# A change to a kernel

A Trainium2 kernel in raw Bass. Each change is traced through the code before it is run; then its result is given, and at the end why.

## The inputs

From the reference program:

~~~python
kernel_name = 'mk_sandwich_d1_jaxref_r8_4d51bd'
~~~

The reference program's inputs, by name, type and shape:

~~~text
L0_attn_x: float32 [4, 512, 128]
L0_attn_Wq: float32 [128, 128]
L0_attn_Wk: float32 [128, 128]
L0_attn_Wv: float32 [128, 128]
L0_attn_Wo: float32 [128, 128]
L0_ffn_w_ln1: float32 [128]
L0_ffn_Wq: float32 [128, 1024]
L0_ffn_Wkva: float32 [128, 48]
L0_ffn_Wkvb: float32 [16, 512]
L0_ffn_Wo: float32 [1024, 128]
L0_ffn_w_ln2: float32 [128]
L0_ffn_Wgate: float32 [128, 8]
L0_ffn_expert_bias: float32 [8]
L0_ffn_Wg: float32 [8, 128, 64]
L0_ffn_Wu: float32 [8, 128, 64]
L0_ffn_Wd: float32 [8, 64, 128]
L0_ffn_sWg: float32 [1, 128, 64]
L0_ffn_sWu: float32 [1, 128, 64]
L0_ffn_sWd: float32 [1, 64, 128]
~~~

## The kernel

This version passes the check below. Parts that the changes do not touch are left out, as marked.

~~~python
from contextlib import ExitStack
import concourse.bass as bass
from concourse import mybir
F32 = mybir.dt.float32
F32R = mybir.dt.float32r
BF16 = mybir.dt.bfloat16
ALU = mybir.AluOpType
ACT = mybir.ActivationFunctionType
AX = mybir.AxisListType
P = 128
B, T, C = 4, 512, 128
NT = T // P
H = 16
G, HG = 4, 4
D1 = C // H
NOPE, ROPE, LAT = 32, 32, 16
D2 = NOPE + ROPE
DK2 = LAT + ROPE
E, I = 8, 64
EPS = 1e-5
MROW = 96
TWO_ONES = 1.0 + 0x3F80 / 2.0 ** 23
NEG = -1e30
FILLS = 11
VALUES_AT = ((0, 1), (1, 0), (1, 2), (2, 0))
UNITS = 10
PHASES = ((1, 0), (1, 1), (1, 2), (2, 0), (1, 3), (2, 1), (2, 2), (2, 3))
NG = G * len(PHASES)
LAYER = [PHASES[n // G][0] for n in range(NG)]
SEQ = [PHASES[n // G][1] for n in range(NG)]
MSTEPS = [sum(4 if LAYER[m] == 1 else 2 for m in range(n)) for n in range(NG + 1)]
def first_group(layer, b):
    return G * PHASES.index((layer, b))
def beside():
    def prep1(b, at):
        names = ("ln1", "ln1n", "x1T", "q1", "k1", "parts1", "parts1b", "store1")
        return [(*slot, name, b, 0) for slot, name in zip((*at, at[-1]), names)]
    def row(b, *stages):
        out = []
        for (n, h), name, part in stages:
            out.append((n, h, name, b, part))
            if name in ("o1y", "lnb", "route"):
                out.append((*divmod(HG * n + h + 1, HG), name + "2", b, part))
        return out
# ... lines 45 to 54 stand in the diff
    plan += [(pre, 0, name, 0, 0) for name in ("ln1", "ln1n", "consts", "x1T", "q1", "k1", "parts1", "parts1b", "v1",
                                                 "v1c", "store1")]
    plan += [(pre, 0, "load1", 0, g) for g in range(G)]
    plan += [(pre, 0, name, 1, 0) for name in ("ln1", "ln1n", "x1T", "q1", "k1")]
    plan += row(1, ((-2, 0), "v1", 0), ((-2, 0), "parts1", 0), ((-2, 2), "parts1b", 0), ((-2, 3), "store1", 0),
                ((4, 2), "v1c", 0))
    plan += [(1 + g, 0, "load1", 1, g) for g in range(G)]
    plan += row(0, ((0, 2), "wprod", 0), ((0, 3), "wturn", 0))
    plan += [(part // HG, part % HG, "clear2", 0, part) for part in range(G + 1)]
    plan += prep1(2, ((1, 1), (1, 2), (1, 3), (2, 1), (2, 2), (2, 3), (3, 1)))
    plan += row(2, ((4, 3), "v1", 0), ((8, 2), "v1c", 0))
    plan += [(5 + g, 0, "load1", 2, g) for g in range(G)]
    plan += row(0, ((5, 0), "o1T", 0), ((5, 1), "o1y", 0), ((6, 0), "lna", 0), ((6, 2), "lna2", 0), ((7, 0), "lnb", 0),
                ((7, 1), "x2T", 0), ((7, 2), "kst", 0), ((7, 2), "latv", 0), ((7, 3), "qabs", 0), ((7, 3), "kst2", 0),
                ((8, 0), "qabs", 1), ((8, 0), "ropeA", 0), ((8, 1), "ropeB", 0), ((8, 1), "ropeA", 1),
                ((8, 2), "ropeB", 1), ((8, 2), "ropeA", 2), ((8, 3), "ropeB", 2), ((8, 3), "ropeA", 3),
                ((9, 0), "ropeB", 3), ((9, 1), "load2", 0), ((9, 3), "load2", 1), ((10, 2), "load2", 2),
                ((11, 2), "load2", 3))
    plan += prep1(3, ((9, 1), (9, 2), (9, 3), (10, 0), (10, 1), (10, 3), (11, 0)))
    plan += row(3, ((10, 2), "v1", 0), ((12, 2), "v1c", 0))
    plan += [(12, g, "load1", 3, g) for g in range(G)]
    plan += row(1, ((9, 1), "o1T", 0), ((9, 3), "o1y", 0), ((10, 2), "lna", 0), ((11, 0), "lna2", 0), ((11, 2), "lnb", 0),
                ((12, 0), "x2T", 0), ((12, 1), "kst", 0), ((12, 1), "latv", 0), ((12, 2), "qabs", 0),
                ((12, 3), "qabs", 1), ((12, 3), "kst2", 0), ((13, 0), "ropeA", 0), ((13, 1), "ropeB", 0),
                ((13, 1), "ropeA", 1), ((13, 2), "ropeB", 1), ((13, 2), "ropeA", 2), ((13, 3), "ropeB", 2),
                ((13, 3), "ropeA", 3), ((14, 0), "ropeB", 3), ((16, 3), "load2", 0), ((17, 0), "load2", 1),
                ((17, 1), "load2", 2), ((17, 2), "load2", 3))
    plan += row(2, ((13, 0), "o1T", 0), ((13, 1), "o1y", 0), ((14, 0), "lna", 0), ((14, 2), "lna2", 0), ((15, 0), "lnb", 0),
                ((15, 2), "x2T", 0), ((15, 3), "qabs", 0), ((16, 0), "qabs", 1), ((16, 1), "kst", 0),
                ((16, 2), "latv", 0), ((16, 2), "kst2", 0), ((17, 0), "ropeA", 0), ((17, 1), "ropeB", 0),
                ((17, 1), "ropeA", 1), ((17, 2), "ropeB", 1), ((17, 2), "ropeA", 2), ((17, 3), "ropeB", 2),
                ((17, 3), "ropeA", 3), ((18, 0), "ropeB", 3), ((21, 0), "load2", 0), ((22, 0), "load2", 1),
                ((23, 0), "load2", 2), ((24, 0), "load2", 3))
    plan += row(0, ((20, 0), "experts_in", 0))
    plan += row(0, ((18, 1), "o2T", 0), ((18, 2), "o2y", 0), ((19, 0), "rms2", 0), ((20, 1), "x3T", 0), ((20, 2), "logit", 0),
                ((20, 3), "route", 0), ((20, 3), "shared", 0), ((21, 1), "pairA", 0), ((21, 3), "combT", 0),
                ((22, 0), "pairB", 0), ((22, 2), "pairA", 1), ((22, 3), "pairB", 1), ((23, 1), "pairA", 2),
                ((23, 2), "pairB", 2), ((24, 3), "pairA", 3), ((25, 0), "pairB", 3), ((25, 1), "y3", 0), ((25, 3), "fin", 0))
    plan += row(3, ((21, 0), "o1T", 0), ((21, 1), "o1y", 0), ((21, 3), "lna", 0), ((22, 1), "lna2", 0), ((22, 3), "lnb", 0),
                ((23, 0), "x2T", 0), ((23, 1), "qabs", 0), ((23, 2), "qabs", 1), ((23, 2), "ropeA", 0),
                ((23, 3), "ropeB", 0), ((23, 3), "ropeA", 1), ((24, 0), "ropeB", 1), ((24, 0), "ropeA", 2),
                ((24, 1), "ropeB", 2), ((24, 1), "kst", 0), ((24, 2), "latv", 0), ((24, 2), "kst2", 0),
                ((24, 2), "ropeA", 3), ((24, 3), "ropeB", 3), ((25, 0), "load2", 0), ((26, 0), "load2", 1),
                ((27, 0), "load2", 2), ((28, 0), "load2", 3))
    plan += experts(1, 25, False)
# ... lines 100 to 111 stand in the diff
TAKES = {"turnmax": (1, 0, 0, 0), "x1T": (1, 0, 0, 0), "q1": (2, 0, 1, 0), "k1": (2, 0, 1, 0), "v1": (1, 0, 0, 0), "wprod": (2, 0, 0, 0),
         "wturn": (1, 0, 0, 0), "ln1": (0, 1, 0, 0), "ln1n": (0, 0, 0, 1), "o1T": (1, 0, 0, 0), "o1y": (1, 0, 0, 0), "o1y2": (0, 1, 0, 0),
         "lna2": (0, 1, 0, 0), "lnb": (0, 0, 0, 1), "x2T": (1, 0, 0, 0), "kst": (2, 0, 1, 0),
         "latv": (1, 0, 0, 0), "qabs": (1, 0, 0, 0), "ropeA": (2, 0, 1, 0), "o2T": (2, 0, 0, 0), "o2y": (1, 1, 0, 0),
         "rms2": (0, 0, 0, 1), "x3T": (1, 0, 0, 0), "logit": (1, 0, 0, 0), "combT": (1, 0, 0, 0), "shared": (2, 0, 0, 0),
         "pairA": (2, 0, 0, 0), "pairB": (1, 0, 0, 0), "y3": (1, 1, 0, 0)}
BANK0, NORM0, JOB0, TILE0, TURN_OF = {}, {}, {}, {}, []
_n = [0, 0, 0, 0]
for _, _, _stage, _b, _part in BESIDE:
    BANK0[_stage, _b, _part], NORM0[_stage, _b], JOB0[_stage, _b, _part], TILE0[_stage, _b] = _n
    if _stage in ("x1T", "x2T", "x3T"):
        TURN_OF.append(_n[0])
    _n = [a + t for a, t in zip(_n, TAKES.get(_stage, (0, 0, 0, 0)))]
BANK = []
for _u in range(_n[0]):
    _k = _u - BANK0["o2T", B - 1, 0]
    BANK.append(4 if _u == BANK0["y3", B - 1, 0] else 6 + _u % 2 if _k < 0 else (6, 7, 0, 1, 2, 3)[_k % 6])
# ... lines 129 to 134 stand in the diff
        QTILE[_stage, _b, _part] = len(QTILE)
SCALE_OF, TURN_ORDER, _k = {}, {}, 0
for _, _, _stage, _b, _ in BESIDE:
    if _stage in ("ln1", "o1y2", "lna2", "o2y", "y3"):
        _k += 1
        SCALE_OF[{"ln1": "ln1n", "o1y2": "lna", "lna2": "lnb", "o2y": "rms2", "y3": "fin"}[_stage], _b] = _k
        _k += _stage == "lna2"
    if _stage in ("ln1n", "lnb", "rms2"):
        TURN_ORDER[_stage, _b] = len(TURN_ORDER)
ONT_AFTER, _k = {}, 0
for _, _, _stage, _b, _ in BESIDE:
    if _stage in ("o1T", "o2T"):
        _k += TAKES[_stage][0]
        ONT_AFTER[_stage, _b] = _k
def block_program(nc, x, wqkv, wo1, wkva, wq_nope, wq_rope, wkvb, wo2, ln1w, ln2w, wgate, gbias, wgu, wgu_s, wd,
                  wd_s, ident, masks, rope1, ropek, ropeq, rank, expert_rows, out):
    with ExitStack() as ctx:
        def sb(name, shape, dt=F32):
            return ctx.enter_context(nc.sbuf_tensor(name, shape, dt))
        def sem(name):
            return ctx.enter_context(nc.semaphore(name))
        wqkv_sb = sb("wqkv_sb", [P, 5, C])
        wo1_sb = sb("wo1_sb", [P, C])
        wkva_sb = sb("wkva_sb", [P, 2, P])
        wqr_sb = sb("wqr_sb", [P, 2, 4, P])
        wabs_sb = sb("wabs_sb", [P, 2, P])
        wco_sb = sb("wco_sb", [P, 2, C])
        ln1w_sb = sb("ln1w_sb", [P, 1])
        ln2w_sb = sb("ln2w_sb", [P, 1])
        wgate_sb = sb("wgate_sb", [P, E])
        gbias_sb = sb("gbias_sb", [P, E])
        ident_sb = sb("ident_sb", [P, P])
        identb = sb("identb", [P, P], BF16)
        maskb = sb("maskb", [P, 2, P], BF16)
        rope1_sb = sb("rope1_sb", [P, 2, T])
        ropek_sb = sb("ropek_sb", [P, 2, T])
        ropeq_sb = sb("ropeq_sb", [P, 2, T])
        rank_sb = sb("rank_sb", [P, NT, E])
        erow = sb("erow", [P, 4, P], F32R)
        half = sb("half", [P, NT])
        xs = [sb(f"x{b}", [P, NT, C]) for b in range(B)]
        xn = sb("xn", [P, NT, C])
        y_b = sb("y_b", [P, NT, C])
        stats = sb("stats", [P, NT, 6])
        mv = [sb(f"mv{k}", [P, NT, 2]) for k in range(4)]
        ve = [sb(f"ve{k}", [P, NT]) for k in range(4)]
        rstd = [sb(f"rstd{k}", [P, NT]) for k in range(4)]
        nmean = [sb(f"nmean{k}", [P, NT]) if k != 2 else None for k in range(4)]
        sq = sb("sq", [P, NT])
        rstd_xn, nmean_xn = sb("rstd_xn", [P, NT]), sb("nmean_xn", [P, NT])
        sums = sb("sums", [P, NT])
        xT2 = sb("xT2", [P, T])
        terms = sb("terms", [P, 2, 2, T])
        whole = sb("whole", [P, 2, T])
        vc = sb("vc", [P, NT, C])
        QS1 = sb("QS1", [P, H, T], BF16)
        KS1 = sb("KS1", [P, H, T], BF16)
        V1 = sb("V1", [P, NT, H, 32])
        QC = sb("QC", [P, 2, 2, T], F32R)
        QS2 = sb("QS2", [P, H, T], F32R)
        K1 = sb("K1", [P, 2, T], F32R)
        K2 = sb("K2", [P, 2, T], F32R)
        V2 = sb("V2", [P, 2, NT, 32])
        NM = sb("NM", [P, NT, H])
        MB = sb("MB", [P, NT, 3, HG], BF16)
        MRest = sb("MRest", [P, NT, HG])
        MF = sb("MF", [P, NT, 2, HG], F32R)
        MP = sb("MP", [3 * HG, 2, T])
        PA = sb("PA", [P, 8, 2 * T])
        PC = sb("PC", [P, 4, 2, 256])
        OT = sb("OT", [P, T])
        rec = sb("rec", [P, NT, HG])
        ON1 = sb("ON1", [P, NT, H * D1])
        ONT = sb("ONT", [P, 2, T])
        CT = sb("CT", [P, T], F32R)[:]
        pa_flat = PA[:].rearrange("p a t -> p (a t)")[:, 8 * T:16 * T]
        pc_flat = PC[:].rearrange("p a b t -> p (a b t)")
        wqn_sb = pa_flat[0:NOPE, 0:H * C].rearrange("d (h c) -> d h c", h=H)
        wo2_sb = pa_flat[0:NOPE, H * C:2 * H * C].rearrange("d (h c) -> d h c", h=H)
        masks_sb = pc_flat[:, 0:2 * P].rearrange("p (a b) -> p a b", a=2)
# ... lines 215 to 254 left out
        bank_full = sem("bank_full")
# ... lines 256 to 272 left out
        tanh_ready, gated, h_ready = sem("tanh_ready"), sem("gated"), sem("h_ready")
# ... lines 274 to 285 left out
        def was_read(u):
            return bank_read[BANK[u]], USE[u] + 1
        def stream(engine_main, stages):
            for n in range(-3, LAST + 1):
                for hh in range(HG):
                    if n >= -2:
                        engine_main(n, hh)
                    for m, h, stage, b, part in BESIDE:
# ... lines 294 to 297 left out
        def _(sp):
# ... lines 299 to 369 left out
            def fin(b, _):
                sp.wait_ge(out_ready, b + 1)
                sp.dma_start(out_seq[b], xs[b][:]).then_inc(out_sent, 16)
            stream(lambda n, hh: None, dict(turnmax=turnmax, ln1=ln1, store1=store1, load1=load1, qabs=store2("qabs"), ropeB=store2("ropeB"),
                              load2=load2, experts_in=experts_in, fin=fin))
            sp.wait_ge(out_sent, 16 * B)
        @block.tensor
        def _(pe):
# ... lines 378 to 397 left out
            def scores_t(dst, n, h, j):
# ... lines 399 to 401 left out
                else:
                    for keys in (K1, K2):
                        pe.matmul(dst, keys[:, SEQ[n] % 2, q0:q0 + P], QS2[:, h, q0:T], start=(keys is K1), stop=False)
# ... lines 405 to 508 left out
            def wturn(b, _):
                u = BANK0["wturn", 0, 0]
                pe.wait_ge(*was_read(u - 1))
# ... lines 512 to 556 left out
            def logit(b, _):
                pe.wait_ge(xT3_ready, b + 1)
                dst = bank(BANK0["logit", b, 0])
# ... lines 560 to 562 left out
            def shared(b, _):
                pe.wait_ge(loaded_late, 16 * len(LATE_LOADS))
                for k in range(2):
                    project(BANK0["shared", b, 0] + k, wgus_sb[:, k, :], xT3, rows=I)
            def pairA(b, part):
                for k in range(2):
                    project(BANK0["pairA", b, part] + k, wgu_sb[:, part, k, :], xT3)
            def combT(b, _):
                pe.wait_ge(comb_ready, b + 1)
                dst = bank(BANK0["combT", b, 0])
# ... lines 573 to 575 left out
            def pairB(b, part):
                pe.wait_ge(ct_low, b + 1)
                project(BANK0["pairB", b, part], erow[:, part, :], CT)
            def y3(b, _):
# ... lines 580 to 582 left out
                dst = bank(BANK0["y3", b, 0])
# ... lines 584 to 589 left out
            def y3part(b, part):
                pe.wait_ge(h_ready, 5 * b + part + 1)
                dst = ps[:, BANK[BANK0["y3", b, 0]], :]
# ... lines 593 to 599 left out
            stream(main, dict(
                y3part=y3part, turnmax=turnmax, x1T=turn_tile("x1T"), q1=q1, k1=k1, v1=v1, wprod=wprod, wturn=wturn, o1T=o1T,
# ... lines 602 to 604 left out
                x3T=turn_tile("x3T"), logit=logit, shared=shared, pairA=pairA, combT=combT, pairB=pairB, y3=y3))
        @block.scalar
        def _(act):
# ... lines 608 to 709 left out
            def logit(b, _):
# ... lines 711 to 744 left out
            def rms2(b, _):
                act.wait_ge(scale_ready, SCALE_OF["rms2", b])
                tile_free("rms2", b)
                affine(xn, hres[b], rstd[2], None).then_inc(xn_ready, 1)
            def fin(b, _):
                act.wait_ge(scale_ready, SCALE_OF["fin", b])
                affine(y_c, y_c, rstd[3], nmean[3]).then_inc(yc_normed, 1)
            def combT(b, _):
                src = full(BANK0["combT", b, 0])
                act.activation(CT[0:E, :], src[0:E, :], ACT.Copy).then_inc(ct_high, 1)
            def tanh(stage):
                def _(b, part):
                    k = 5 * b + (0 if stage == "shared" else part + 1)
                    rows = I if stage == "shared" else P
# ... lines 759 to 763 left out
            stream(main, dict(
                turnmax=turnmax, x1T=take("x1T", xT1, xT1_ready), v1=v1, parts1=parts1, parts1b=parts1b,
                o1T=turned("o1T"), o1y=o1y, ln1n=ln1n, lna=lna, lnb=lnb, lnb2=lnb2, rms2=rms2, fin=fin,
                x2T=take("x2T", xT2[:], xT2_ready, ln1w_sb[:]), kst2=kst2, latv=latv, qabs=qabs, ropeB=ropeB,
                o2T=turned("o2T"), x3T=take("x3T", xT3, xT3_ready, ln2w_sb[:]), logit=logit, combT=combT,
                shared=tanh("shared"), pairA=tanh("pairA")))
        @block.gpsimd
        def _(pool):
# ... lines 772 to 803 left out
            def fin(b, _):
# ... lines 805 to 855 left out
            stream(lambda n, hh: None, dict(
                clear2=clear2, ln1=scale("ln1", 0), q1=add_terms("q1"), k1=add_terms("k1"), parts1=parts1, parts1b=parts1b, v1c=v1c,
                o1y2=scale("o1y2", 1), lna=lna, lna2=lna2, kst=add_terms("kst"), ropeA=add_terms("ropeA"), ropeB=ropeB,
                o2y=scale("o2y", 2), y3=scale("y3", 3), fin=fin))
        @block.vector
        def _(dve):
# ... lines 862 to 943 left out
            def rotation(stage, table):
                def _(b, part):
# ... lines 946 to 954 left out
                    dve.wait_ge(*was_read(u + 1))
# ... lines 956 to 962 left out
                                full(u)[:, 0:H * LAT].rearrange("p (h r) -> p r h", h=H)).then_inc(bank_read[bank_of(u)], 1)
                dve.tensor_copy(wco_t.rearrange("p a b -> p (a b)"), full(u + 1)[:, 0:H * LAT])\
                   .then_inc(bank_read[bank_of(u + 1)], 1)
            def wturn(b, _):
                u = BANK0["wturn", 0, 0]
                dve.tensor_copy(wco_sb[:].rearrange("p a b -> p (a b)"), full(u)[:, 0:2 * P]).then_inc(bank_read[bank_of(u)], 1)
                dve.wait_ge(*was_read(u))
                dve.sem_inc(consts_ready, 1)
            def o1y2(b, _):
                dve.wait_ge(y_ready, b + 1)
                if b:
                    dve.wait_ge(hres_ready, b)
                moments(y_b, 1)
                layer_var(1)
            def lna2(b, _):
                dve.wait_ge(x1_ready, b + 1)
                moments(xs[b], 1)
                layer_var(1)
            def kst2(b, _):
                j = JOB0["kst", b, 0]
                dve.wait_ge(k_high, b + 1)
                dve.tensor_tensor(K2[0:2 * DK2, b % 2, :], whole[0:2 * DK2, j % 2, :],
                                  K1[0:2 * DK2, b % 2, :].bitcast(F32), ALU.subtract).then_inc(k_low, 1)
                dve.wait_ge(k_low, b + 1)
                dve.sem_inc(job_done[j % 2], 1)
            def qabs(b, part):
                u, c = BANK0["qabs", b, part], QTILE["qabs", b, part]
                dve.wait_ge(q_high, c + 1)
                if c:
                    dve.wait_ge(q_low, c)
                dve.tensor_tensor(QC[:, c % 2, 1, :], full(u), QC[:, c % 2, 0, :].bitcast(F32), ALU.subtract)\
                   .then_inc(q_low, 1)
                dve.wait_ge(q_low, c + 1)
                dve.sem_inc(bank_read[bank_of(u)], 1)
            def o2y(b, _):
                u = BANK0["o2y", b, 0]
                dve.wait_ge(hres_ready, b + 1)
                dve.tensor_tensor(hres[b], hres[b], full(u).rearrange("p (t c) -> p t c", t=NT), ALU.add)\
                   .then_inc(bank_read[bank_of(u)], 1)
                dve.wait_ge(*was_read(u))
                moments(hres[b], 2)
                step(dve.tensor_tensor(sums[:], mv[2][:, :, 0], mv[2][:, :, 0], ALU.mult))
                dve.scalar_tensor_tensor(out=ve[2][:], in0=sums[:], scalar=EPS, in1=mv[2][:, :, 1], op0=ALU.add,
                                         op1=ALU.add).then_inc(var_ready, 1)
            def wide(v):
                return v.unsqueeze(2).to_broadcast([P, NT, E])
            def logit(b, _):
                u = BANK0["logit", b, 0]
                dve.tensor_tensor(lg, full(u)[:, 0:NT * E].rearrange("p (t e) -> p t e", t=NT),
                                  gbias_sb[:].unsqueeze(1).to_broadcast([P, NT, E]), ALU.add).then_inc(bank_read[bank_of(u)], 1)
                dve.wait_ge(*was_read(u))
                step(dve.tensor_reduce(mx, lg, AX.X, ALU.max))
                dve.tensor_tensor(key, lg, wide(mx), ALU.subtract).then_inc(gate_in, 1)
            def choose(prob, chosen):
                step(dve.tensor_reduce(mx, prob, AX.X, ALU.max))
                step(dve.tensor_tensor(eq, prob, wide(mx), ALU.is_ge))
                step(dve.tensor_tensor(key, eq, rank_sb[:], ALU.mult))
                step(dve.tensor_reduce(mx, key, AX.X, ALU.max))
                step(dve.tensor_tensor(chosen, key, wide(mx), ALU.is_equal))
            def route(b, _):
                dve.wait_ge(gate_exp, b + 1)
                choose(probs, s1)
                step(dve.scalar_tensor_tensor(out=lg, in0=s1, scalar=-2.0, in1=probs, op0=ALU.mult, op1=ALU.add))
            def route2(b, _):
                choose(lg, s2)
                step(dve.tensor_tensor(s1, s1, s2, ALU.add))
                step(dve.tensor_tensor(s2, probs, s1, ALU.mult))
                step(dve.tensor_reduce(mx, s2, AX.X, ALU.add))
                step(dve.reciprocal(sums[:], mx))
                dve.tensor_tensor(comb, s2, wide(sums[:]), ALU.mult).then_inc(comb_ready, 1)
            def combT(b, _):
                u = BANK0["combT", b, 0]
                dve.wait_ge(ct_high, b + 1)
                dve.tensor_tensor(CT[32:32 + E, :], full(u)[0:E, :], CT[0:E, :].bitcast(F32), ALU.subtract)\
                   .then_inc(ct_low, 1)
                dve.wait_ge(ct_low, b + 1)
                dve.sem_inc(bank_read[bank_of(u)], 1)
            def gate(stage):
                def _(b, part):
                    u = BANK0[stage, b, part]
# ... lines 1043 to 1048 stand in the diff
                    dve.sem_inc(bank_read[bank_of(u)], 1)
                    last = dve.scalar_tensor_tensor(out=HH[0:rows, row, :], in0=gs[0:rows, :], scalar=0.5,
                                                    in1=full(u + 1)[0:rows, :], op0=ALU.mult, op1=ALU.mult)
                    last.then_inc(bank_read[bank_of(u + 1)], 1)
                    if stage == "shared":
                        dve.wait_ge(*was_read(u + 1))
                        dve.sem_inc(h_ready, 1)
                return _
            def pairB(b, part):
                u = BANK0["pairB", b, part]
                v = BANK0["pairA", b, part] + 1
                dve.wait_ge(*was_read(v))
                dve.tensor_tensor(HH[:, part, :], HH[:, part, :], full(u), ALU.mult).then_inc(h_ready, 1)
                dve.wait_ge(h_ready, 5 * b + part + 2)
                dve.sem_inc(bank_read[bank_of(u)], 1)
            def y3(b, _):
                u = BANK0["y3", b, 0]
                if b:
                    dve.wait_ge(out_ready, b)
                dve.tensor_tensor(y_c, hres[b], full(u).rearrange("p (t c) -> p t c", t=NT), ALU.add)\
                   .then_inc(bank_read[bank_of(u)], 1)
                dve.wait_ge(*was_read(u))
                moments(y_c, 3)
                layer_var(3)
            dve.memset(KS1[64:P].bitcast(F32), 0.0).then_inc(consts_ready, 1)
            stream(main, dict(
                ln1=ln1, consts=consts, q1=rotation("q1", rope1_sb), k1=rotation("k1", rope1_sb), wprod=wprod, wturn=wturn,
                o1y2=o1y2, lna2=lna2, kst=rotation("kst", ropek_sb), kst2=kst2, qabs=qabs,
                ropeA=rotation("ropeA", ropeq_sb), o2y=o2y, logit=logit, route=route, route2=route2, combT=combT,
                shared=gate("shared"), pairA=gate("pairA"), pairB=pairB, y3=y3))
def _constants(np):
    ident = np.eye(P, dtype=np.float32)
    k_above_q = np.triu(np.full((P, P), NEG, np.float32), 1)
    masks = np.stack([k_above_q, k_above_q.T], axis=1)
    t = np.arange(T, dtype=np.float32)[:, None]
    def table(freqs):
        ang = (t * freqs[None, :].astype(np.float32)).astype(np.float32).astype(np.float64)
        return np.cos(ang).astype(np.float32).T, np.sin(ang).astype(np.float32).T
    half1 = D1 // 2
    cos1, sin1 = table(1.0 / np.float32(10000.0) ** (np.arange(half1, dtype=np.float32) / np.float32(half1)))
    d = np.arange(D1)
    rope1 = np.stack([cos1[d % half1], np.where(d < half1, -1, 1)[:, None].astype(np.float32) * sin1[d % half1]], axis=1)
    rope1 = np.repeat(rope1, H, axis=0)
    cos2, sin2 = table(1.0 / np.float32(100000.0) ** (np.arange(0, ROPE, 2, dtype=np.float32) / np.float32(ROPE)))
    d = np.arange(ROPE)
    rope2 = np.stack([cos2[d // 2], np.where(d % 2 == 0, -1, 1)[:, None].astype(np.float32) * sin2[d // 2]], axis=1)
    ropeq = np.tile(rope2, (HG, 1, 1))
    plain = np.zeros((LAT, 2, T), np.float32)
    plain[:, 0] = 1
    ropek = np.concatenate([plain, rope2, plain, rope2, np.zeros((P - 2 * DK2, 2, T), np.float32)])
    rank = np.broadcast_to(np.arange(E, 0, -1, dtype=np.float32), (P, NT, E))
    rows = np.zeros((P, E // 2, P), np.float32)
    for e in range(E):
        for r in (e, 32 + e):
            rows[r, e // 2, I * (e % 2):I * (e % 2) + I] = 1
    return dict(ident=ident, masks=masks, rope1=rope1, ropek=ropek, ropeq=ropeq, rank=rank, expert_rows=rows)
def _layouts(np, w):
    a = {k: np.asarray(v) for k, v in w.items()}
    d, h = np.meshgrid(np.arange(D1), np.arange(H), indexing="ij")
    plain1, turned1 = (h * D1 + d).ravel(), (h * D1 + (d + D1 // 2) % D1).ravel()
    wq, wk = a["L0_attn_Wq"], a["L0_attn_Wk"]
    wqkv = np.stack([wq[plain1].T, wq[turned1].T, wk[plain1].T, wk[turned1].T, a["L0_attn_Wv"].T], axis=1)
    kva = a["L0_ffn_Wkva"]
    zeros = np.zeros((C, P - 2 * DK2), kva.dtype)
    turned = np.arange(ROPE) ^ 1
    kturned = np.concatenate([np.zeros((C, LAT), kva.dtype), kva[:, LAT:][:, turned]], axis=1)
    wkva = np.stack([np.concatenate([kva, kva, zeros], axis=1), np.concatenate([kturned, kturned, zeros], axis=1)], axis=1)
    wq2 = a["L0_ffn_Wq"].reshape(C, H, D2)
    rope = wq2[:, :, NOPE:]
    wq_rope = np.stack([rope.reshape(C, G, P), rope[:, :, turned].reshape(C, G, P)], axis=1)
    wkvb = a["L0_ffn_Wkvb"].reshape(LAT, H, NOPE).transpose(2, 1, 0)
    wo2 = a["L0_ffn_Wo"].reshape(H, D2, C)[:, :NOPE].transpose(1, 0, 2)
    wg, wu = (a[k].reshape(E // 2, 2, C, I).transpose(2, 0, 1, 3).reshape(C, E // 2, P) for k in ("L0_ffn_Wg", "L0_ffn_Wu"))
    return dict(
        x=a["L0_attn_x"].reshape(B * T, C), wqkv=wqkv, wo1=a["L0_attn_Wo"].T, wkva=wkva,
        wq_nope=wq2[:, :, :NOPE].transpose(2, 1, 0), wq_rope=wq_rope, wkvb=wkvb, wo2=wo2,
        ln1w=a["L0_ffn_w_ln1"].reshape(C, 1), ln2w=a["L0_ffn_w_ln2"].reshape(C, 1), wgate=a["L0_ffn_Wgate"],
        gbias=np.broadcast_to(a["L0_ffn_expert_bias"], (P, E)), wgu=np.stack([wg, wu], axis=2),
        wgu_s=np.stack([a["L0_ffn_sWg"][0], a["L0_ffn_sWu"][0]], axis=1),
        wd=a["L0_ffn_Wd"].reshape(E // 2, P, C).transpose(1, 0, 2), wd_s=a["L0_ffn_sWd"][0])
# ... lines 1129 to 1139 left out
~~~

## The check

Each version is built for the chip and then run in the instruction-level simulator with its race detector on. The run must end, and the outputs must be finite and agree with the reference within bounds. A version can fail by a data race, a semaphore race, a deadlock, NaN or inf, wrong values, a read of memory that it has not written, or a refusal by the build. The simulator fills memory that was never written with NaN and refuses most reads of bytes that still belong to an earlier tile. The race detector takes semaphore waits and drains, with what follows from them, as order. Queue order serves between TensorE's matmuls and transposes, except in the row-tile case below; on another engine it does not order a compute instruction's write after an earlier compute instruction's read, whatever the distance. It also counts as data races, when nothing orders them, two engines on one PSUM bank and 32-partition quadrant, reads included; two matmuls from different row tiles of one tiling mode into one bank and quadrant; and two Pool instructions in which different Q7 cores both read or both write the same 16 partitions, the cores being counted from each operand's start partition. A wait on an engine's compute instruction covers its earlier compute instructions. Most reads of SBUF or PSUM bytes last written under another tensor's name are refused, padding included.

## Change 1, to the kernel above

~~~diff
--- before.py
+++ after.py
@@ -45,10 +45,10 @@
     def experts(b, n, tight):
         k = 4 * n
         order = [("o2T", 0), ("o2y", 0), ("rms2", 0), ("x3T", 0), ("logit", 0), ("route", 0), ("shared", 0), ("pairA", 0),
-                 ("combT", 0), ("pairB", 0), ("pairA", 1), ("pairB", 1), ("pairA", 2), ("pairB", 2), ("pairA", 3),
+                 ("pairA", 1), ("combT", 0), ("pairB", 0), ("pairA", 2), ("pairB", 1), ("pairA", 3), ("pairB", 2),
                  ("pairB", 3), ("y3", 0), ("fin", 0)]
-        slots = ((1, 2, 3, 4, 5, 6, 6, 7, 9, 9, 10, 10, 11, 11, 12, 12, 13, 14) if tight else
-                 (1, 2, 4, 5, 6, 7, 7, 8, 10, 10, 11, 12, 12, 13, 13, 14, 15, 17))
+        slots = ((1, 2, 4, 5, 6, 7, 7, 8, 9, 10, 11, 11, 12, 12, 13, 14, 14, 15) if tight else
+                 (1, 2, 4, 5, 6, 7, 7, 8, 9, 10, 11, 12, 12, 13, 14, 14, 15, 17))
         return row(b, *((divmod(k + s, HG), name, part) for s, (name, part) in zip(slots, order)))
     plan = [(n - 1, 1, "turnmax", n, 0) for n in range(NG)]
     pre = -3
@@ -100,12 +100,11 @@
     two = experts(2, 29, True)
     plan += [e for e in two if e[2] not in ("y3", "fin")]
     plan += row(3, ((33, 1), "o2T", 0), ((33, 1), "o2y", 0)) + row(2, ((33, 1), "y3", 0))
-    plan += row(3, ((33, 1), "rms2", 0)) + row(2, ((33, 1), "fin", 0))
-    plan += row(3, ((33, 2), "x3T", 0), ((33, 2), "logit", 0), ((33, 2), "shared", 0), ((33, 2), "pairA", 0),
-                ((33, 2), "route", 0), ((34, 0), "pairA", 1), ((34, 0), "combT", 0), ((34, 0), "y3part", 0),
-                ((34, 0), "pairA", 2), ((34, 0), "pairB", 0), ((34, 0), "y3part", 1), ((34, 0), "pairA", 3),
-                ((34, 0), "pairB", 1), ((34, 0), "y3part", 2), ((34, 0), "pairB", 2), ((34, 0), "y3part", 3),
-                ((34, 0), "pairB", 3), ((34, 0), "y3part", 4), ((34, 0), "y3", 0), ((34, 1), "fin", 0))
+    plan += row(3, ((33, 1), "rms2", 0), ((33, 1), "x3T", 0), ((33, 1), "logit", 0)) + row(2, ((33, 1), "fin", 0))
+    plan += [(33, 2, name, 3, part) for name, part in (
+        ("route", 0), ("shared", 0), ("route2", 0), ("pairA", 0), ("pairA", 1), ("combT", 0), ("pairA", 2), ("y3part", 0),
+        ("pairB", 0), ("y3part", 1), ("pairB", 1), ("pairA", 3), ("y3part", 2), ("pairB", 2), ("y3part", 3), ("pairB", 3),
+        ("y3part", 4), ("y3", 0), ("fin", 0))]
     return sorted(plan, key=lambda e: (e[0], e[1]))
 BESIDE = beside()
 LAST = max(e[0] for e in BESIDE)
@@ -129,6 +128,11 @@
 USE = [BANK[:_u].count(BANK[_u]) for _u in range(_n[0])]
 def bank_of(u):
     return BANK[u]
+GATED_BEFORE, _u = {}, None
+for _, _, _stage, _b, _part in BESIDE:
+    if _stage in ("shared", "pairA"):
+        GATED_BEFORE[_stage, _b, _part] = _u
+        _u = BANK0[_stage, _b, _part] + 1
 QTILE = {}
 for _, _, _stage, _b, _part in BESIDE:
     if _stage in ("qabs", "ropeB"):
@@ -1043,6 +1047,8 @@
                     k = 5 * b + (0 if stage == "shared" else part + 1)
                     rows, row = (I, 4) if stage == "shared" else (P, part)
                     dve.wait_ge(tanh_ready, k + 1)
+                    if GATED_BEFORE[stage, b, part] is not None:
+                        dve.wait_ge(*was_read(GATED_BEFORE[stage, b, part]))
                     dve.scalar_tensor_tensor(out=gs[0:rows, :], in0=sg[0:rows, k % 2, :], scalar=1.0,
                                              in1=full(u)[0:rows, :], op0=ALU.add, op1=ALU.mult).then_inc(gated, 1)
                     dve.wait_ge(gated, k + 1)
~~~

### Trace

1. The hunks in order.
   - `experts`: `pairA 1` moves ahead of `combT`, and `pairA 2` and `pairA 3` each move ahead of one `pairB`; both slot tuples are rewritten. Touches plan order, units of banks 6/7, gs, sg, HH and CT.
   - Tail of the plan: `x3T` and `logit` of b=3 move to (33,1), before `fin` of b=2. All remaining b=3 stages go to (33,2), with `route2` listed by hand.
   - New table `GATED_BEFORE`: the second unit of the previous `shared`/`pairA`.
   - `gate`: a new DVE wait on `was_read(GATED_BEFORE[...])` before gs is written.

2. Tuple lengths. `order` has 18 entries: o2T, o2y, rms2, x3T, logit, route, shared, A0, A1, combT, B0, A2, B1, A3, B2, B3, y3, fin. The tight tuple has 18 values and so has the other. `zip` drops nothing.

3. Order in `experts`. `route` at slot 7 makes `row` add `route2` at slot 8. Stable sorting gives route, shared, then route2, A0 (8), A1 (9), combT (10). `pe.wait_ge(comb_ready, b + 1)` in combT is fed by route2 earlier in the order. b=1 runs from 101=(25,1) to 117=(29,1). b=2 runs from 117=(29,1) to 130=(32,2), since y3 and fin are filtered out. Groups 24-27 of layer 2, b=2 have their values by n=29, h=0 under `VALUES_AT`, so o2T at (29,1) still has its place. o2T and o2y keep slots 1 and 2.

4. gs. Each gate writes `gs`, then reads it into HH. Is the next gs write ordered after that read? In the old order combT or pairB supplied a wait between neighbours; now A0 and A1 are adjacent, and queue order does not cover a write after a read on DVE. The new line waits on `bank_read[BANK[u_prev+1]]` reaching `USE+1`. The HH instruction itself carries `last.then_inc(bank_read[bank_of(u + 1)], 1)`, so the wait names its completion. b=0 shared has None, and nothing earlier used gs. A0 of b=1 waits for shared of b=1; shared of b=3 waits for A3 of b=2. This closes.

5. Can that wait hang or be met by another increment? The awaited increment is issued earlier on the same DVE queue. Increments on one bank follow its uses, since the next use is written only after the former one is read. `_u` is reset to None before the loop and updated after the store. No key is missing: every shared and pairA entry is in BESIDE.

6. sg. Gate index k = 5b + 0..4 still rises in order shared, A0, A1, A2, A3. For b=3, k = 15..19 in slots 1,0,1,0,1. The ACT writer's guard is in lines 759 to 763, left out. The old tail already ran shared, A0, then A1 with no pairB between, so a k-indexed guard meets nothing new in kind. `tanh_ready` k+1 and `gated` k+1 still match.

7. Two-bank section (b=1, 2). Units alternate 6/7. A0 takes two, A1 two, combT one, B0 one, A2 two. A DVE gate frees both of its banks before combT is reached, and combT frees its bank after `ct_low`. Every engine walks the same list, and each of these bank waits is for the read of a unit from a stage earlier in it. B0 after A1 waits `was_read(v)` for A0's second unit, a past count of the monotone semaphore.

8. Six-bank tail, k from o2T of b=3: o2T 0,1 (banks 6,7); o2y 2 (0); y3 of b=2 3 (1); x3T 4 (2); logit 5 (3); shared 6,7 (6,7); A0 8,9 (0,1); A1 10,11 (2,3); combT 12 (6); A2 13,14 (7,0); B0 15 (1); B1 16 (2); A3 17,18 (3,6); B2 19 (7); B3 20 (0); y3 21 (bank 4). Reuse: A2 needs shared's second and A0's first unit freed; B0 needs A0's second; B1 A1's first; A3 A1's second and combT; B2 A2's first; B3 A2's second. DVE reads each of those in an earlier stage. No cycle.

9. y3part against h_ready. y3part p waits for 15+p+1. shared gives 16 and pairB p gives 17+p. The list has y3part 0 after shared, y3part 1 after B0, 2 after B1, 3 after B2, 4 after B3. pairB adds in order 0,1,2,3, so `5 * b + part + 2` is exact. B1 directly after B0 touches another HH row, and both A0 and A1 are complete by their waits.

10. HH across blocks. A0 of b=3 overwrites rows read by y3 of b=2. The gate waits for tanh, which follows a b=3 projection issued on PE after y3 of b=2; PE matmuls complete in program order. The same holds for shared of b=1 and 2. CT: combT of b+1 still follows B3 of b on PE, and comb_ready/ct_low counts are unchanged.

11. x3T and logit of b=3 before fin of b=2. ACT now copies xT3 and takes logit first, then runs fin on y_c. Could fin's lateness block logit? ACT logit depends on PE logit and DVE logit, neither of which needs fin of b=2; DVE y3 of b=3 waits `out_ready` 3, far later. DVE's own order (o2y, y3 of b=2, logit) is unaltered, because fin has no DVE part. SCALE_OF keeps o2y of b=3 before y3 of b=2. Aliases of y_c and xT3 are not printed; Pool's fin could already overlap ACT's x3T copy.

12. route before shared in the tail. DVE route ends in `step`; shared touches gs, sg and HH; route2 then uses lg, s2, s1, probs. That interleave already held in `experts` (route 7, shared 7, route2 8). `gate_exp` 4 comes from ACT logit, earlier. Without `row`, route2 would be missing, but it is named, once, before combT.

13. LAST falls from 34 to 33. Does `main` at n=34 matter? NG=32, the last values fall before o2T at (33,1), and o2T through B0 all depend on them. The main bodies are left out. What the b=3 tail consumes had to be issued before the stages that wait for it at (33,1), as x3T at (33,2) consumed it before. SP fin and `sp.wait_ge(out_sent, 16 * B)` still run.

14. Weighing. No fault was found. The riskiest new access is the back-to-back gs write of A1 after A0's HH read, closed by `dve.wait_ge(*was_read(GATED_BEFORE[stage, b, part]))`. What remains are the unprinted sg guard and main bodies. The forecast is a pass.

Verdict before the run: it passes the check (chance of passing: 86 in 100).

### Result

The version passed the check.

## Why change 1 passed

A near version failed with a data race:

~~~text
RaceCondition: Single-core race (core 0)
WRITE(KS1) without proper synchronization with prior op READ(KS1) which is DVE instruction #850, but this WRITE is only synchronized with DVE instructions through #849.
Prior Instruction I-8745 : DVE TensorScalarPtr wait:S[bank_full]>=174 out=[dt.float32@QS1_set:[[4096, 128], [1, 512]]] in=[dt.float32@KS1_set+1024:[[4096, 128], [1, 512]], 0.5, dt.float32@ps_set+3584:[[4096, 128], [1, 512]]] op0=AluOpType.mult reverse0=False op1=AluOpType.mult reverse1=False apply_transpose=False is_tensor_scalar_addr=False is_scalar_tensor_tensor=True is_tensor_tensor_scan=False negate_second_output=False  update:S[bank_read7]++1
[cut]
~~~

From that version to this one:

~~~diff
--- before.py
+++ after.py
@@ -129,4 +129,9 @@
 def bank_of(u):
     return BANK[u]
+GATED_BEFORE, _u = {}, None
+for _, _, _stage, _b, _part in BESIDE:
+    if _stage in ("shared", "pairA"):
+        GATED_BEFORE[_stage, _b, _part] = _u
+        _u = BANK0[_stage, _b, _part] + 1
 QTILE = {}
 for _, _, _stage, _b, _part in BESIDE:
@@ -1043,4 +1048,6 @@
                     rows, row = (I, 4) if stage == "shared" else (P, part)
                     dve.wait_ge(tanh_ready, k + 1)
+                    if GATED_BEFORE[stage, b, part] is not None:
+                        dve.wait_ge(*was_read(GATED_BEFORE[stage, b, part]))
                     dve.scalar_tensor_tensor(out=gs[0:rows, :], in0=sg[0:rows, k % 2, :], scalar=1.0,
                                              in1=full(u)[0:rows, :], op0=ALU.add, op1=ALU.mult).then_inc(gated, 1)
~~~

The easiest place to break was the scratch `gs`. The reorder puts `pairA 1` directly after `pairA 0`. Each gate writes `gs`, then reads it in the second `scalar_tensor_tensor`, which writes `HH`. `dve.wait_ge(gated, k + 1)` covers only the first operation, and the rule stated with the check says DVE queue order does not order a write after an earlier read.

The near version lacked only the table and the wait. Its message names as prior reader a `TensorScalarPtr` with input `KS1_set+1024`, scalar 0.5, input `ps_set+3584` and update `bank_read7`. That is the gate's second operation: 3584 / 512 = bank 7, its `full(u + 1)`. So `gs` lies in KS1 and `HH` in QS1. The next write was ordered only through #849, the reader being #850. The writer is cut from the message. The reader's output starts at offset 0 of QS1 on 128 partitions, which is `HH` row 0, so it is `pairA 0`; the next `gs` write is `pairA 1`'s, and the added wait stands directly before that write. The block is b=1 or 2, since b=0 keeps `combT` and `pairB 0` between the two, and `pairA 0` of the b=3 tail has its second unit in bank 1.

Here `dve.wait_ge(*was_read(GATED_BEFORE[stage, b, part]))` waits for the increment that the HH operation itself carries. Where `combT` or `pairB` stands between gates, their own `ct_low` and `h_ready` waits already cover it.

On a chip. No chip run of this version is shown, and a pass in the simulator leaves that open.

The trace in hindsight. The forecast was right. Step 4 decided it: it found the adjacent gates, the write after a read, and the closing wait, which is what the near version's run shows.

Step 4 is false in "nothing earlier used gs": the message places those bytes in KS1, which the DVE memset and layer 1 use earlier. It is also false in "combT or pairB supplied a wait between neighbours" for the old b=3 tail, where `route` and `route2` stood between `pairA 0` and `pairA 1`. Nor did either stand between `shared` and `pairA 0` in any block; there the `shared` gate's own `dve.wait_ge(*was_read(u + 1))` supplied the wait.

The bank list of step 8 and the slots of step 3 recount correctly. Steps 6, 11 and 13 leaned on left-out lines (the sg guard, the aliases of `y_c` and `xT3`, the main bodies); the pass settles those for the simulator only.

To carry over. When a reorder makes two DVE stages with a shared scratch tile adjacent, check that the second stage's write waits for the first stage's last read, not merely for the operation that filled the scratch.
